# A change to a kernel

A Trainium2 kernel in raw Bass. Each change is traced through the code before it is run; then its result is given, and at the end why.

## The inputs

From the reference program:

~~~python
kernel_name = 'mk_early_fusion_embed_d1_tok_img1024_r4_f1084b'
~~~

The reference program's inputs, by name, type and shape:

~~~text
x: float32 [8, 3, 256, 256]
x_txt: int32 [8, 128]
L0_tok_scharr: float32 [2, 1, 3, 3]
L0_txt_base_weight: float32 [256, 8000]
L0_txt_lora_A: float32 [8000, 16]
L0_txt_lora_B: float32 [16, 256]
L0_attn_w_qkv: float32 [768, 256]
L0_attn_w_out: float32 [256, 256]
L0_ffn_router_DE: float32 [256, 8]
L0_ffn_w1_eDF: float32 [8, 256, 704]
L0_ffn_w3_eDF: float32 [8, 256, 704]
L0_ffn_w2_eFD: float32 [8, 704, 256]
L0_ffn_ws1_DF: float32 [256, 704]
L0_ffn_ws3_DF: float32 [256, 704]
L0_ffn_ws2_FD: float32 [704, 256]
~~~

## The kernel

This version passes the check below. Parts that the changes do not touch are left out, as marked.

~~~python
from contextlib import ExitStack
import concourse.bass as bass
from concourse import mybir
ALU = mybir.AluOpType
ACT = mybir.ActivationFunctionType
AX = mybir.AxisListType
F32 = mybir.dt.float32
F32R = mybir.dt.float32r
BF16 = mybir.dt.bfloat16
I32 = mybir.dt.int32
P = 128
# ... lines 12 to 37 stand in the diff
    (24, "v", 0, 1), (24, "v", 1, 1), (24, "v", 2, 1),
]
BANK = {(what, n): i % 3 for i, (_, what, n, _) in enumerate(USES)}
PROLOGUE = [("loraT", 0), ("loraT", 1), ("lora", 0), ("lora", 1), ("lora", 2), ("lora", 3),
            ("xT", 0), ("xT", 1), ("qk", 0), ("qk", 2), ("qk", 1), ("qk", 3), ("shift", 0),
# ... lines 43 to 45 left out
PLACE = {("qk", 0): 0, ("qk", 2): 1, ("qk", 1): 2, ("qk", 3): 3}
HALVES = 24
class Signal:
    def __init__(self, sem, per, by=1):
        self.sem, self.per, self.by = sem, per, by
    def at(self, batch, n=None):
        return (batch * self.per + (self.per if n is None else n + 1)) * self.by
def embed_block_moe_kernel(nc, x, x_txt, scharr, base_rows, lora_A, lora_B, w_qkvT, w_outT, router,
                           w1, w3, w2, ws1, ws3, ws2, out):
    NB, C, IMG, D = x.shape
    TXT = x_txt.shape[1]
    TOK = IMG + TXT
    NT = TOK // P
    HEADS = 16
# ... lines 60 to 64 left out
    DC = D // P
    G = 4
    NG = HEADS // G
# ... lines 68 to 78 left out
    with ctx:
        def sb(name, shape, dt, scope=ctx):
            return scope.enter_context(nc.sbuf_tensor(name, shape, dt))
        def ps(name, shape, dt):
            return ctx.enter_context(nc.psum_tensor(name, shape, dt))
        def signal(name, per, by=1):
            return Signal(ctx.enter_context(nc.semaphore(name)), per, by)
# ... lines 86 to 88 left out
        sm_ps = ps("sm_ps", [P, 2, 512], F32)
# ... lines 90 to 93 left out
        before = sb("before", [P, P], BF16)
# ... lines 95 to 105 left out
        at = [0]
# ... lines 107 to 113 left out
        probs_room = room(3 * G * TOK)
        probs = probs_room.rearrange("p (s g t) -> p s g t", s=3, g=G)
        at[0] = 0
# ... lines 117 to 124 left out
        gray = sb("gray", [P, 4, D + 2], F32)
# ... lines 126 to 130 left out
        xT = [sb(f"xT_{s}", [P, DC, TOK], F32R) for s in ("high", "low")]
# ... lines 132 to 135 left out
        tanh = sb("tanh", [P, 2, TOK], F32)
        half_u = sb("half_u", [P, TOK], F32)
        rest = sb("rest", [P, 2, TOK], F32)
        attn = sb("attn", [P, NT, D], F32)
        ot = sb("ot", [P, TOK], F32)
# ... lines 141 to 147 stand in the diff
        rden = sb("rden", [P, NT, G], F32)
        best = sb("best", [P, NT], F32)
        gate = sb("gate", [P, NT], F32)
        wqkv = [sb(f"wqkv_{s}", [P, DC, 3 * D], F32R) for s in ("high", "low")]
        wo = [sb(f"wo_{s}", [P, DC, D], F32R) for s in ("high", "low")]
# ... lines 153 to 159 left out
        sp_passed, pool_passed, dve_passed, pe_passed, act_passed = (
# ... lines 161 to 168 left out
        x_loaded = signal("x_loaded", 1, 16)
        picture0_step = sem("picture0_step")
        gray_begun = signal("gray_begun", 1)
        product_made = signal("product_made", 18)
        product_added = signal("product_added", 18)
# ... lines 174 to 180 left out
        KINDS = {"attn_back": 4, "shift": 4, "xT": 2, "attnT": 2, "qk": 4, "proj": 3, "x2T": 2,
                 "router": 1, "gate": 6, "up": 6, "down": 3, "v": 3, "loraT": 2, "lora": 4}
        made = {k: signal(f"{k}_made", n) for k, n in KINDS.items()}
        taken = {k: signal(f"{k}_taken", n) for k, n in KINDS.items()}
        high = {k: signal(f"{k}_high", KINDS[k]) for k in ("xT", "attnT", "x2T", "qk")}
        tanh_made = signal("tanh_made", 6)
        mid_high = signal("mid_high", 6)
        mid_low = signal("mid_low", 6)
        part2_made = signal("part2_made", 4)
        parts_made = signal("parts_made", 4)
        parts_out = signal("parts_out", 4, 16)
# ... lines 192 to 198 stand in the diff
        st_made = signal("st_made", 12 * NG)
        exp_made = signal("exp_made", 12 * NG)
        pv_made = signal("pv_made", 12)
        ot_copied = signal("ot_copied", 4)
        rden_made = signal("rden_made", 4)
# ... lines 204 to 242 left out
        midT_e = [a[:, :, :].rearrange("p c t -> p (c t)") for a in xT]
# ... lines 244 to 275 left out
        SPLIT_AT = {q + 1: f for q, what, f, _ in USES if what == "up"}
# ... lines 277 to 279 left out
        def uses_of(phase):
            if phase == "prologue":
                return [(None, what, n, 1) for what, n in PROLOGUE]
            front, back, core_ = phase != NB - 1 and phase != "end", phase != 0, phase != "end"
            return [u for u in USES if {1: front, 0: core_, -1: back}[u[3]]]
# ... lines 285 to 306 left out
        def head_rows(g):
            return g // 2, (g % 2) * G * DH
        block = ctx.enter_context(nc.Block())
        @block.sync
        def _(sp):
            def load_x(b):
                if isinstance(b, int) and b == 1:
                    sp.wait_ge(picture0_step, 3)
                elif not isinstance(b, int) or b > 1:
                    sp.wait_ge(product_made.sem, product_made.at(b - 2, 1))
# ... lines 317 to 326 left out
            def write_parts(b, tiles):
                if tiles[0] == 0 and not (isinstance(b, int) and b == 0):
                    for g in range(NG):
                        sp.wait_ge(stack_in[g].sem, stack_in[g].at(b - 1))
                for m in tiles:
                    sp.wait_ge(parts_made.sem, parts_made.at(b, PLACE["qk", m]))
                    sp.dma_start(parts_dram[:, m].rearrange("a p t -> p a t"), parts[:, :, m, :]
                                 ).then_inc(parts_out.sem, 16)
            def load_stack(b, g):
                sp.wait_ge(parts_out.sem, parts_out.at(b, 1 if g == 0 else None))
                sp.sem_inc(sp_passed, 1)
# ... lines 338 to 340 left out
                for i, (pq, pk) in enumerate(PARTS):
                    for dst, part, tile in ((q_st, pq, m), (k_st, pk, 2 + m)):
                        sp.dma_start(dst[DH * i:DH * i + DH, G * g:G * g + G, :],
                                     parts_dram[part, tile, row:row + G * DH, :]
                                     .rearrange("(h d) t -> d h t", d=DH)).then_inc(stack_in[g].sem, 16)
            def send_shift(b, g):
                sp.wait_ge(taken["shift"].sem, taken["shift"].at(b, g))
                sp.dma_start(shift_dram[:, G * g:G * g + G, :], shift_T[:, :]).then_inc(shift_out.sem, 16)
            def bring_shift(b, g):
                sp.wait_ge(shift_out.sem, shift_out.at(b, g))
                for a in range(3):
                    sp.dma_start(q_st[KROWS + a:KROWS + a + 1, G * g:G * g + G, :],
                                 shift_dram[a:a + 1, G * g:G * g + G, :]).then_inc(shift_in[g].sem, 16)
# ... lines 354 to 361 left out
            def store_out(b):
                sp.wait_ge(taken["down"].sem, taken["down"].at(b))
# ... lines 364 to 402 left out
            def body(j, front, back, conv, load, carry):
# ... lines 404 to 412 left out
                if front:
# ... lines 414 to 417 left out
                if front:
                    write_parts(f, (1, 3))
                send_shift(j, 3)
                if front:
# ... lines 422 to 425 left out
                if front:
# ... lines 427 to 445 left out
            for e in range(3):
                load_expert(e)
                if e:
                    sp.wait_ge(expert_in[(e - 1) % 2], 64 * ((e - 1) // 2 + 1))
                    sp.sem_inc(expert_ready, 1)
# ... lines 451 to 454 left out
            for e in range(3, E):
# ... lines 456 to 459 left out
                sp.sem_inc(expert_ready, 1)
            sp.wait_ge(expert_in[(E - 1) % 2], 64 * ((E - 1) // 2 + 1))
            sp.sem_inc(expert_ready, 1)
        @block.gpsimd
        def _(pool):
# ... lines 465 to 481 left out
            def add_product(b, n):
                pool.wait_ge(product_made.sem, product_made.at(b - 1, n))
# ... lines 484 to 487 left out
            def norm_scale(which, b):
                pool.wait_ge(ln_aggr[which].sem, ln_aggr[which].at(b))
                pool.sem_inc(pool_passed, 1)
# ... lines 491 to 495 left out
            def low_mid(b, f):
                n = FT[f]
                pool.wait_ge(mid_high.sem, mid_high.at(b, f))
                nc.gpsimd.tensor_tensor(mid[1][0:n, f, :], mid_f[0:n, f % 2, :], mid[0][0:n, f, :].bitcast(F32),
                                        ALU.subtract).then_inc(mid_low.sem, 1)
            def part3(b, m):
                n = PLACE["qk", m]
# ... lines 503 to 508 stand in the diff
                                             bass.IndirectOffsetOnAxis(ids[:, b:b + 1], 0)).then_inc(lora_in, 16)
            for b in range(NB):
                nc.gpsimd.indirect_dma_start(h[:, NT * b + 2, :], None, base_rows[:, :],
                                             bass.IndirectOffsetOnAxis(ids[:, b:b + 1], 0)).then_inc(text_in, 16)
# ... lines 513 to 516 left out
            assert made_n[0] == CORE_CONSTS
            norm_scale(0, 0)
            for n in range(2):
                add_product(1, n)
            for m in (0, 2, 1, 3):
# ... lines 522 to 527 stand in the diff
            const(nc.gpsimd.iota(iota_k[:, :], [[P, COLS]], base=0, channel_multiplier=0, allow_small_or_imprecise_dtypes=True))
            const(nc.gpsimd.memset(lower_e[:, :, :], 1.0))
            pool.wait_ge(consts_made, made_n[0])
            const(nc.gpsimd.affine_select(out=lower_e[:, :, :], in_=lower_e[:, :, :], compare_op=ALU.is_gt, fill=0.0,
                                          base=0, pattern=[[1, E], [-1, E]], channel_multiplier=0))
# ... lines 533 to 544 stand in the diff
                    if q in SPLIT_AT and back:
                        low_mid(b, SPLIT_AT[q])
                    for n in range(18):
                        if PRODUCT_AT[n] == q and conv:
# ... lines 549 to 554 stand in the diff
            body(NB - 2, True, True, False)
            body(NB - 1, False, True, False)
            norm_scale(1, NB - 1)
            for f in range(NF):
                low_mid(NB - 1, f)
# ... lines 560 to 563 left out
            def pick_slots(k, i, n):
                nc.gpsimd.tensor_copy(slot_i[:, i:i + 1], slot_of[:, bass.ds(k, 1)]).then_inc(slot_picked, 1)
                pool.wait_ge(slot_picked, n)
                pool.sem_inc(pool_passed, 1)
            def scatter(k, i, n):
# ... lines 569 to 572 left out
                pool.sem_inc(pool_passed, 1)
# ... lines 574 to 603 left out
            pool.wait_ge(row_out[0], 16 * (TILES // 2 + 1))
            pool.wait_ge(row_out[1], 16 * (TILES // 2))
        @block.scalar
        def _(act):
            def begin_gray(b):
# ... lines 609 to 614 stand in the diff
                if not (isinstance(b, int) and b == 1 and n < 2):
                    act.wait_ge(product_added.sem, product_added.at(b - 1, n - 2))
                if n < 2:
                    act.wait_ge(gray_begun.sem, gray_begun.at(b - 1))
                    nc.scalar.activation(product[:, n % 2], x_in[:, n + 1], ACT.Copy, scale=GRAY[n + 1]
                                         ).then_inc(product_made.sem, 1)
                else:
                    f, k = divmod(n - 2, 8)
                    nc.scalar.activation(product[:, n % 2], gray_rows(k + 1), ACT.Copy, scale=taps[:, f, k + 1:k + 2]
                                         ).then_inc(product_made.sem, 1)
# ... lines 625 to 631 left out
            def exps(j, step, half):
                for hh in (2 * half, 2 * half + 1):
                    act.wait_ge(st_made.sem, st_made.at(j, 4 * step + hh))
                    if not (isinstance(j, int) and j == 0 and step < 3):
                        act.wait_ge(pv_made.sem, pv_made.at(j, step - 3))
                    nc.scalar.activation(probs[:, step % 3, hh, :], st_ps[:, hh % 2, 0:TOK], ACT.Exp,
                                         scale=DH ** -0.5).then_inc(exp_made.sem, 1)
            def copy_high(kind, n, b, dst):
                act.wait_ge(made[kind].sem, made[kind].at(b, n))
                nc.scalar.activation(dst[0][:, n, :], bank(kind, n)[:, 0:TOK], ACT.Copy).then_inc(high[kind].sem, 1)
            def copy_ot(j, g):
                act.wait_ge(pv_made.sem, pv_made.at(j, 3 * g + 2))
                if not (isinstance(j, int) and j == 0 and g == 0):
                    act.wait_ge(made["attn_back"].sem, made["attn_back"].at(j, g - 1))
                nc.scalar.activation(ot[:, :], pv_ps[:, 0:TOK], ACT.Copy).then_inc(ot_copied.sem, 1)
            def copy_shift(b, g):
                act.wait_ge(made["shift"].sem, made["shift"].at(b, g))
                if not (isinstance(b, int) and b == 0 and g == 0):
                    act.wait_ge(shift_out.sem, shift_out.at(b, g - 1))
                nc.scalar.activation(shift_T[:, :], bank("shift", g).bitcast(BF16)[0:3 * G, 0:TOK], ACT.Copy
                                     ).then_inc(taken["shift"].sem, 1)
            def part1(b, m):
                n = PLACE["qk", m]
                act.wait_ge(made["qk"].sem, made["qk"].at(b, n))
                if not (isinstance(b, int) and b == 0):
                    act.wait_ge(parts_out.sem, parts_out.at(b - 1))
                nc.scalar.activation(parts[:, 0, m, :], bank("qk", m)[:, 0:TOK], ACT.Copy).then_inc(high["qk"].sem, 1)
            def part2(b, m):
                n = PLACE["qk", m]
                act.wait_ge(taken["qk"].sem, taken["qk"].at(b, n))
                nc.scalar.activation(parts[:, 1, m, :], rest[:, n % 2, :], ACT.Copy).then_inc(part2_made.sem, 1)
            def copy_v(b, t):
                act.wait_ge(made["v"].sem, made["v"].at(b, t))
# ... lines 665 to 668 left out
            def tanh_of(b, f):
                act.wait_ge(made["gate"].sem, made["gate"].at(b, f))
                act.wait_ge(taken["gate"].sem, taken["gate"].at(b, f - 2) if f >= 2 else taken["gate"].at(b - 1))
                n = FT[f]
                nc.scalar.activation(tanh[0:n, f % 2, :], bank("gate", f)[0:n, 0:TOK], ACT.Tanh, scale=0.5
                                     ).then_inc(tanh_made.sem, 1)
            def high_mid(b, f):
                act.wait_ge(taken["up"].sem, taken["up"].at(b, f))
                if not (isinstance(b, int) and b == 0):
                    act.wait_ge(made["down"].sem, made["down"].at(b - 1))
                n = FT[f]
                nc.scalar.activation(mid[0][0:n, f, :], mid_f[0:n, f % 2, :], ACT.Copy).then_inc(mid_high.sem, 1)
            def gate_exponential(b):
# ... lines 682 to 684 left out
                nc.scalar.activation(gate[:, :], best[:, :], ACT.Exp, scale=-1.0).then_inc(gate_exp.sem, 1)
            act.wait_ge(taps_halved, 1)
            for n in range(2):
                act.wait_ge(made["loraT"].sem, n + 1)
# ... lines 689 to 693 left out
            for n in range(2):
                copy_high("xT", n, 0, xT)
# ... lines 696 to 707 left out
            def body(j, front, back, conv, end=False):
                f, b, c = j + 1, j - 1, j + 2
                for q in range(HALVES):
# ... lines 711 to 714 left out
                    for at_q, what, n, _ in USES:
                        if at_q == q - 1 and what == "qk" and front:
                            part2(f, n)
                    for at_q, what, n, ahead in USES:
                        if at_q != q or not {1: front, 0: not end, -1: back}[ahead]:
                            continue
                        if what == "shift":
                            copy_shift(j + ahead, n)
                        elif what == "xT":
                            copy_high("xT", n, f, xT)
                        elif what == "attnT":
                            if n == 0 and not (isinstance(b, int) and b == 0):
                                act.wait_ge(made["up"].sem, made["up"].at(b - 1))
                            copy_high("attnT", n, b, attnT)
                        elif what == "x2T":
                            if n == 0:
                                act.wait_ge(made["proj"].sem, made["proj"].at(b))
                            copy_high("x2T", n, b, x2T)
                        elif what == "qk":
                            part1(f, n)
                        elif what == "router":
                            act.wait_ge(router_made.sem, router_made.at(b))
                            if not (isinstance(b, int) and b == 0):
                                act.wait_ge(taken["up"].sem, taken["up"].at(b - 1))
                            nc.scalar.activation(router_T, bank("router", 0)[0:E, 0:TOK], ACT.Copy
                                                 ).then_inc(router_copied.sem, 1)
                        elif what == "gate":
# ... lines 742 to 755 left out
                if front:
# ... lines 757 to 780 left out
            def e_split_w2(k, i):
# ... lines 782 to 785 left out
                act.sem_inc(act_passed, 1)
# ... lines 787 to 819 left out
        def _(dve):
            V = nc.vector
            dve.wait_ge(ids_in, 16)
            V.tensor_scalar(ids_n[:, :], ids[:, :], 0, VOCAB, ALU.is_lt, ALU.mult).then_inc(ids_step, 1)
# ... lines 824 to 828 left out
            def split(dst, src, loaded, count):
# ... lines 830 to 833 left out
                V.tensor_tensor(dst[1], src, dst[0].bitcast(F32), ALU.subtract).then_inc(w_split, 1)
            def as3(room_, c):
                return room_.rearrange("p (c n) -> p c n", c=c)
            def edges(b, filters=range(2)):
                for f in filters:
# ... lines 839 to 842 left out
                    V.scalar_tensor_tensor(out=edge[:, f], in0=edge[:, f], scalar=-1.0, in1=edge[:, f],
                                           op0=ALU.mult, op1=ALU.max).then_inc(edge_step.sem, 1)
# ... lines 845 to 848 left out
            def norm_stats(which, b, tiles=range(NT)):
                if not (isinstance(b, int) and b == 0):
                    dve.wait_ge(ln_done[which].sem, ln_done[which].at(b - 1))
                dve.sem_inc(dve_passed, 1)
# ... lines 853 to 855 left out
            def norm_aggr(which, b):
                dve.wait_ge(ln_stats[which].sem, ln_stats[which].at(b))
                dve.sem_inc(dve_passed, 1)
                for t in range(NT):
                    V.bn_aggr(mv[:, which, t, :], stats[:, which, t, :]).then_inc(ln_aggr[which].sem, 1)
            def norm_apply(which, b, dst, tiles=range(NT)):
                dve.wait_ge(ln_rstd[which].sem, ln_rstd[which].at(b))
                for t in tiles:
                    V.tensor_scalar(dst[:, t, :], h[:, bass.ds(b * NT + t, 1), :].rearrange("p a d -> p (a d)"),
                                    mv[:, which, t, 0:1], rstd[:, which, t:t + 1], ALU.subtract, ALU.mult
                                    ).then_inc(ln_done[which].sem, 1)
            def low_part(kind, n, b, dst):
                dve.wait_ge(high[kind].sem, high[kind].at(b, n))
                V.tensor_tensor(dst[1][:, n, :], bank(kind, n)[:, 0:TOK], dst[0][:, n, :].bitcast(F32), ALU.subtract
                                ).then_inc(taken[kind].sem, 1)
            def rest_of(b, m):
                n = PLACE["qk", m]
                dve.wait_ge(high["qk"].sem, high["qk"].at(b, n))
                if not (isinstance(b, int) and b == 0 and n < 2):
                    dve.wait_ge(parts_made.sem, parts_made.at(b, n - 2))
                V.tensor_tensor(rest[:, n % 2, :], bank("qk", m)[:, 0:TOK], parts[:, 0, m, :], ALU.subtract
                                ).then_inc(taken["qk"].sem, 1)
# ... lines 878 to 900 stand in the diff
                    dve.wait_ge(taken["attn_back"].sem, taken["attn_back"].at(j, g - 1))
                rows = bank("attn_back", g)[:, 0:NT * P].rearrange("p (t h d) -> p t h d", t=NT, h=G)
                V.reciprocal(rden[:, :, :], rows[:, :, :, DH]).then_inc(rden_made.sem, 1)
                dve.wait_ge(rden_made.sem, rden_made.at(j, g))
                V.tensor_tensor(attn[:, :, G * DH * g:G * DH * (g + 1)].rearrange("p t (h d) -> p t h d", h=G),
                                rows[:, :, :, 0:DH], rden[:, :, :].unsqueeze(3).to_broadcast([P, NT, G, DH]), ALU.mult
                                ).then_inc(taken["attn_back"].sem, 1)
            def add_to_rows(kind, b, t):
                dve.wait_ge(made[kind].sem, made[kind].at(b, t))
                row = h[:, bass.ds(b * NT + t, 1), :].rearrange("p a d -> p (a d)")
                V.tensor_tensor(row, bank(kind, t)[:, 0:D], row, ALU.add).then_inc(taken[kind].sem, 1)
            def take_scores(b):
                dve.wait_ge(made["router"].sem, made["router"].at(b))
# ... lines 914 to 917 left out
                dve.sem_inc(dve_passed, 1)
                V.reduce_max(best[:, :], scores8[:, bass.ds(b * NT, NT), :], axis=AX.X).then_inc(best_found.sem, 1)
            def gate_rows(b):
                dve.wait_ge(gate_exp.sem, gate_exp.at(b))
                V.tensor_scalar(gate[:, :], gate[:, :], 1.0, None, ALU.add).then_inc(gate_step.sem, 1)
                dve.wait_ge(gate_step.sem, gate_step.at(b, 0))
                V.reciprocal(gate[:, :], gate[:, :]).then_inc(gate_step.sem, 1)
                dve.wait_ge(gate_step.sem, gate_step.at(b, 1))
                for t in range(NT):
                    V.tensor_scalar(xn2[:, t, :], xn2[:, t, :], gate[:, t:t + 1], None, ALU.mult
                                    ).then_inc(gated_made.sem, 1)
            def double_silu(b, f):
                n = FT[f]
                dve.wait_ge(tanh_made.sem, tanh_made.at(b, f))
                if not (isinstance(b, int) and b == 0 and f == 0):
                    dve.wait_ge(taken["up"].sem, taken["up"].at(b, f - 1))
                V.scalar_tensor_tensor(out=half_u[0:n, :], in0=tanh[0:n, f % 2, :], scalar=1.0,
                                       in1=bank("gate", f)[0:n, 0:TOK], op0=ALU.add, op1=ALU.mult
                                       ).then_inc(taken["gate"].sem, 1)
            def middle(b, f):
                n = FT[f]
                dve.wait_ge(taken["gate"].sem, taken["gate"].at(b, f))
                dve.wait_ge(made["up"].sem, made["up"].at(b, f))
                dve.wait_ge(mid_low.sem, mid_low.at(b, f - 2) if f >= 2 else mid_low.at(b - 1))
                V.scalar_tensor_tensor(out=mid_f[0:n, f % 2, :], in0=half_u[0:n, :], scalar=0.5,
                                       in1=bank("up", f)[0:n, 0:TOK], op0=ALU.mult, op1=ALU.mult
                                       ).then_inc(taken["up"].sem, 1)
# ... lines 945 to 950 left out
            V.tensor_scalar(taps[:, :, :], taps[:, :, :], 0.5, None, ALU.mult).then_inc(taps_halved, 1)
# ... lines 952 to 955 left out
            pic_step(V.tensor_scalar(middle_rows, x_in[:, 0], GRAY[0], None, ALU.mult))
            for i in (1, 2):
                pic_step(V.scalar_tensor_tensor(out=middle_rows, in0=x_in[:, i], scalar=GRAY[i], in1=middle_rows,
                                                op0=ALU.mult, op1=ALU.add))
            split([w[:, :, :] for w in wqkv], as3(raw[0][:, 0:DC * 3 * D], DC), 0, 16)
            for n in range(2):
                for k in range(9):
                    if n == 0 and k == 0:
                        dve.wait_ge(halo_in.sem, halo_in.at(0))
                    if k == 0:
                        pic_step(V.tensor_scalar(edge[:, n], gray_rows(0), taps[:, n, 0:1], None, ALU.mult))
                    else:
                        pic_step(V.scalar_tensor_tensor(out=edge[:, n], in0=gray_rows(k), scalar=taps[:, n, k:k + 1],
                                                        in1=edge[:, n], op0=ALU.mult, op1=ALU.add))
# ... lines 970 to 974 left out
            def add_lora(n):
                dve.wait_ge(made["lora"].sem, n + 1)
# ... lines 977 to 987 left out
            for n in range(2):
                low_part("xT", n, 0, xT)
            for m in (0, 2, 1, 3):
                rest_of(0, m)
            split([w[:, :, :] for w in wg], as3(raw[0][:, 0:DC * F], DC), 2, 16)
            split([w[:, :, :] for w in wu], as3(raw[1][:, 0:DC * F], DC), 3, 16)
# ... lines 994 to 1000 stand in the diff
            assert splits[0] == SPLITS
            edges(1)
            dve.wait_ge(edge_step.sem, edge_step.at(1))
            norm_stats(0, 1)
            norm_aggr(0, 1)
# ... lines 1006 to 1014 left out
            def choose_experts():
                dve.wait_ge(consts_made, CONSTS)
                step(V.reduce_max(top, scores8[:, :, :], axis=AX.X))
                step(V.tensor_tensor(rt_a, scores8[:, :, :], top.unsqueeze(2).to_broadcast([P, COLS, E]), ALU.is_equal))
                iota_eb = iota_e[:, :].unsqueeze(1).to_broadcast([P, COLS, E])
                step(V.tensor_tensor(rt_a, rt_a, iota_eb, ALU.mult))
                step(V.tensor_reduce(top, rt_a, axis=AX.X, op=ALU.min))
                V.tensor_tensor(onehot, iota_eb, top.unsqueeze(2).to_broadcast([P, COLS, E]), ALU.is_equal
                                ).then_inc(onehot_made, 1)
            def count_tiles():
                dve.wait_ge(rank_made, 1)
                step(V.tensor_copy(count, sm_ps[:, 1, 0:E]))
                step(V.tensor_tensor(rt_e24, count.unsqueeze(2).to_broadcast([P, E, COLS]),
                                     iota_k[:, :].unsqueeze(1).to_broadcast([P, E, COLS]), ALU.is_gt))
                step(V.tensor_reduce(tiles, rt_e24, axis=AX.X, op=ALU.add))
                step(V.tensor_tensor(rt_ee, lower_e[:, :, :], tiles.unsqueeze(1).to_broadcast([P, E, E]), ALU.mult))
                step(V.tensor_reduce(base, rt_ee, axis=AX.X, op=ALU.add))
                step(V.tensor_tensor(last, base, tiles, ALU.add))
            def serve_tiles():
# ... lines 1034 to 1036 left out
                step(V.tensor_reduce(expert, rt_te, axis=AX.X, op=ALU.add))
                step(V.tensor_scalar(expert, expert, float(E - 1), None, ALU.min))
                step(V.tensor_scalar(three, expert, 3.0, -3.0, ALU.is_ge, ALU.mult))
                step(V.tensor_tensor(place, expert, three, ALU.add))
                step(V.tensor_scalar(three, expert, 6.0, -3.0, ALU.is_ge, ALU.mult))
# ... lines 1042 to 1045 left out
            def find_slots():
                step(V.scalar_tensor_tensor(out=rt_a, in0=base.unsqueeze(1).to_broadcast([P, COLS, E]), scalar=float(P),
                                            in1=sm_ps[:, 0, 0:COLS * E].rearrange("p (c e) -> p c e", c=COLS),
                                            op0=ALU.mult, op1=ALU.add))
                step(V.tensor_tensor(rt_a, rt_a, onehot, ALU.mult))
                step(V.tensor_reduce(top, rt_a, axis=AX.X, op=ALU.add))
# ... lines 1052 to 1056 left out
            def tokens_by_tile():
# ... lines 1058 to 1064 left out
                for i in range(2):
                    V.tensor_tensor(tile_val[:, :, i, :], tile_hot,
                                    rt_b[:, 64 + 32 * i:64 + 32 * i + COLS].unsqueeze(2).to_broadcast([P, COLS, TILES]),
                                    ALU.mult).then_inc(slot_cols, 1)
# ... lines 1069 to 1074 left out
            def finish_slots():
                dve.wait_ge(slots_read, COLS)
                step(V.tensor_copy(rt_b[:, 0:TILES], st_ps[:, 0, TILES:2 * TILES]))
                step(V.scalar_tensor_tensor(out=rt_b[:, 32:32 + TILES], in0=st_ps[:, 0, 0:TILES], scalar=64.0,
                                            in1=rt_b[:, 0:TILES], op0=ALU.mult, op1=ALU.add))
                V.tensor_scalar(slot_of[:, :], rt_b[:, 32:32 + TILES], float(NTOK), None, ALU.add).then_inc(routed, 1)
            def body(j, front, back, conv, end=False):
                f, b, c = j + 1, j - 1, j + 2
                for q in range(HALVES):
                    g, i = [(j, 2), (j, 3), (f, 0), (f, 1)][q // 6], 2 * (q % 6)
# ... lines 1085 to 1092 stand in the diff
                        norm_apply(1, b, xn2)
                    if q == 10 and back:
                        take_scores(b)
                    for at_q, what, n, ahead in USES:
                        if at_q != q or not {1: front, 0: not end, -1: back}[ahead]:
                            continue
                        if what == "attn_back":
                            normalise(j + ahead, n)
                        elif what == "xT":
                            low_part("xT", n, f, xT)
                        elif what == "attnT":
                            low_part("attnT", n, b, attnT)
                        elif what == "qk":
# ... lines 1106 to 1114 left out
                        elif what == "gate":
# ... lines 1116 to 1118 left out
                        elif what == "up":
                            middle(b, n)
                        elif what == "down":
                            add_to_rows("down", b, n)
# ... lines 1123 to 1156 left out
            def e_middle(k):
                dve.wait_ge(e_tanh, k + 1)
                V.scalar_tensor_tensor(out=u_e, in0=tanh_e, scalar=1.0, in1=st_ps[:, :, 0:HF],
                                       op0=ALU.add, op1=ALU.mult).then_inc(e_u, 1)
# ... lines 1161 to 1164 left out
                V.scalar_tensor_tensor(out=mid_e, in0=u_e, scalar=0.5, in1=sm_ps[:, :, 0:HF],
                                       op0=ALU.mult, op1=ALU.mult).then_inc(e_mid, 1)
            def e_mid_transposed(k):
                if not (isinstance(k, int) and k == 0):
                    dve.wait_ge(e_down, k)
                for n, (rows, cols, src) in enumerate(MIDT_BLOCKS):
                    dve.wait_ge(e_midT_high, 3 * k + (1 if n == 0 else 3))
                    V.tensor_tensor(midT_e[1][0:rows, cols], src, midT_e[0][0:rows, cols].bitcast(F32), ALU.subtract
                                    ).then_inc(e_midT_low, 1)
            def e_split_w2(k, i):
                place = dve.value_load(route_i[0:1, bass.ds(k + TILES, 1)], min_val=0, max_val=2)
                for n, (rows, f) in enumerate(W2_BLOCKS):
                    dve.wait_ge(e_w2_high, 2 * k + n + 1)
                    V.tensor_tensor(w2_e[i][1][0:rows, f, :], w2_raw(rows, place, f),
                                    w2_e[i][0][0:rows, f, :].bitcast(F32), ALU.subtract).then_inc(e_w2_low, 1)
# ... lines 1180 to 1188 left out
        def _(pe):
# ... lines 1190 to 1195 left out
            def transposes(phase, j, kind, n, b, src, c):
# ... lines 1197 to 1200 left out
                last.then_inc(made[kind].sem, 1)
            def project_qk(phase, j, b, m):
                wait_bank(pe, phase, j, "qk", m)
                pe.wait_ge(taken["xT"].sem, taken["xT"].at(b))
                three_passes(bank("qk", m)[:, 0:TOK],
                             [([w[:, c, m * P:(m + 1) * P] for w in wqkv], [a[:, c, :] for a in xT]) for c in range(DC)]
                             ).then_inc(made["qk"].sem, 1)
            def project_v(phase, j, b, t):
                wait_bank(pe, phase, j, "v", t)
                three_passes(bank("v", t)[:, 0:D],
                             [([a[:, c, t * P:(t + 1) * P] for a in xT], [w[:, c, 2 * D:3 * D] for w in wqkv])
                              for c in range(DC)]).then_inc(made["v"].sem, 1)
            def search_scores(b, g, i):
                hh, t = divmod(i, NT)
# ... lines 1215 to 1217 left out
                if not (isinstance(b, int) and b == 0 and n < 2):
                    pe.wait_ge(smax_found.sem, smax_found.at(b, n - 2))
                MM(sm_ps[:, n % 2, 0:TOK], q_st[0:KROWS, G * g + hh, t * P:(t + 1) * P], k_st[0:KROWS, G * g + hh, :],
                   start=True, stop=True).then_inc(smax_made.sem, 1)
            def transpose_shift(phase, j, b, g):
                wait_bank(pe, phase, j, "shift", g)
                pe.wait_ge(shift_split.sem, shift_split.at(b, g))
                dst = bank("shift", g).bitcast(BF16)
                for t in range(NT):
                    last = nc.tensor.transpose(dst[0:3 * G, t * P:(t + 1) * P],
                                               shift_p[:, t, :, :].rearrange("p a h -> p (a h)"), identb[:, :])
                last.then_inc(made["shift"].sem, 1)
            def scores(j, step, half):
# ... lines 1231 to 1233 left out
                for hh in (2 * half, 2 * half + 1):
                    n = 4 * step + hh
                    if not (isinstance(j, int) and j == 0 and n < 2):
                        pe.wait_ge(exp_made.sem, exp_made.at(j, n - 2))
                    MM(st_ps[:, hh % 2, 0:TOK], k_st[0:KROWS + 3, G * g + hh, kc * P:(kc + 1) * P],
                       q_st[0:KROWS + 3, G * g + hh, :], start=True, stop=True).then_inc(st_made.sem, 1)
            def weigh_values(j, step):
# ... lines 1241 to 1246 left out
                for hh in range(G):
                    last = MM(pv_ps[2 * DH * hh:2 * DH * (hh + 1), 0:TOK], v_sb[:, kc, G * g + hh, :],
                              probs[:, step % 3, hh, :], start=(kc == 0), stop=(kc == NT - 1))
                last.then_inc(pv_made.sem, 1)
            def transpose_back(phase, j, b, g):
                wait_bank(pe, phase, j, "attn_back", g)
                pe.wait_ge(ot_copied.sem, ot_copied.at(b, g))
                for t in range(NT):
                    last = nc.tensor.transpose(bank("attn_back", g)[:, t * P:(t + 1) * P], ot[:, t * P:(t + 1) * P],
                                               ident[:, :])
                last.then_inc(made["attn_back"].sem, 1)
            def project_out(phase, j, b, t):
                wait_bank(pe, phase, j, "proj", t)
                pe.wait_ge(taken["attnT"].sem, taken["attnT"].at(b))
                three_passes(bank("proj", t)[:, 0:D],
                             [([a[:, c, t * P:(t + 1) * P] for a in attnT], [w[:, c, :] for w in wo])
                              for c in range(DC)]).then_inc(made["proj"].sem, 1)
# ... lines 1264 to 1269 left out
            def turn_scores(b):
                pe.wait_ge(router_copied.sem, router_copied.at(b))
                pe.sem_inc(pe_passed, 1)
# ... lines 1273 to 1275 left out
                last.then_inc(made["router"].sem, 1)
            def shared_up(phase, j, b, f, kind, w):
                wait_bank(pe, phase, j, kind, f)
                three_passes(bank(kind, f)[0:FT[f], 0:TOK],
                             [([a[:, c, f * P:f * P + FT[f]] for a in w], [a[:, c, :] for a in x2T])
                              for c in range(DC)]).then_inc(made[kind].sem, 1)
            def shared_down(phase, j, b, t):
                wait_bank(pe, phase, j, "down", t)
# ... lines 1284 to 1286 left out
                three_passes(bank("down", t)[:, 0:D], pairs[:-1], stop=False)
                pe.wait_ge(mid_low.sem, mid_low.at(b))
                three_passes(bank("down", t)[:, 0:D], pairs[-1:], start=False).then_inc(made["down"].sem, 1)
            def rank_tokens():
                pe.wait_ge(onehot_made, 1)
                hot = onehot.rearrange("p c e -> p (c e)")
                MM(sm_ps[:, 0, 0:COLS * E], before[:, :], hot, start=True, stop=False)
                for c in range(1, COLS):
                    MM(sm_ps[:, 0, c * E:COLS * E], onesb[:, :], hot[:, 0:(COLS - c) * E], start=False,
                       stop=(c == COLS - 1))
                for c in range(COLS):
                    last = MM(sm_ps[:, 1, 0:E], onesb[:, :], hot[:, c * E:(c + 1) * E], start=(c == 0),
# ... lines 1299 to 1308 left out
            for n in range(2):
# ... lines 1310 to 1312 left out
                last.then_inc(made["loraT"].sem, 1)
            for n in range(4):
# ... lines 1315 to 1321 left out
                last.then_inc(made["lora"].sem, 1)
            pe.wait_ge(w_split, 1)
            pe.wait_ge(ln_done[0].sem, ln_done[0].at(0))
            for c in range(DC):
                transposes("prologue", -1, "xT", c, 0, xn, c)
# ... lines 1327 to 1337 left out
            def body(phase, j, front, back, end=False):
                f, b = j + 1, j - 1
                for q in range(HALVES + 1):
# ... lines 1341 to 1347 left out
                    if not end and not tail and (q < 12 or front):
# ... lines 1349 to 1353 left out
                    for at_q, what, n, ahead in USES:
                        if at_q != q or not {1: front, 0: not end, -1: back}[ahead]:
                            continue
                        if what == "attn_back":
                            transpose_back(phase, j, j + ahead, n)
                        elif what == "shift":
                            transpose_shift(phase, j, j + ahead, n)
                        elif what == "xT":
                            pe.wait_ge(ln_done[0].sem, ln_done[0].at(f))
                            transposes(phase, j, "xT", n, f, xn, n)
                        elif what == "attnT":
                            pe.wait_ge(taken["attn_back"].sem, taken["attn_back"].at(b))
# ... lines 1366 to 1369 left out
                        elif what == "qk":
# ... lines 1371 to 1377 left out
                        elif what == "gate":
                            shared_up(phase, j, b, n, "gate", wg)
                        elif what == "up":
                            shared_up(phase, j, b, n, "up", wu)
                        elif what == "down":
# ... lines 1383 to 1413 left out
            def e_up_products(k, place):
                if not (isinstance(k, int) and k == 0):
                    pe.wait_ge(e_mid, k)
                e_wide(wx[1], sm_ps, place).then_inc(e_up, 1)
# ... lines 1418 to 1481 left out
~~~

## The check

Each version is built for the chip and then run in the instruction-level simulator with its race detector on. The run must end, and the outputs must be finite and agree with the reference within bounds. A version can fail by a data race, a semaphore race, a deadlock, NaN or inf, wrong values, a read of memory that it has not written, or a refusal by the build. The simulator fills memory that was never written with NaN and refuses most reads of bytes that still belong to an earlier tile. The race detector takes semaphore waits and drains, with what follows from them, as order. Queue order serves between TensorE's matmuls and transposes, except in the row-tile case below; on another engine it does not order a compute instruction's write after an earlier compute instruction's read, whatever the distance. It also counts as data races, when nothing orders them, two engines on one PSUM bank and 32-partition quadrant, reads included; two matmuls from different row tiles of one tiling mode into one bank and quadrant; and two Pool instructions in which different Q7 cores both read or both write the same 16 partitions, the cores being counted from each operand's start partition. A wait on an engine's compute instruction covers its earlier compute instructions. Most reads of SBUF or PSUM bytes last written under another tensor's name are refused, padding included.

## Change 1, to the kernel above

~~~diff
--- before.py
+++ after.py
@@ -12,26 +12,25 @@
 EPS = 1e-5
 GRAY = (0.2989, 0.587, 0.114)
 USES = [
-    (0, "attn_back", 3, -1), (0, "shift", 1, 0),
-    (1, "xT", 0, 1), (1, "xT", 1, 1),
+    (0, "attn_back", 3, -1),
+    (1, "shift", 1, 0), (1, "xT", 0, 1), (1, "xT", 1, 1),
     (2, "attnT", 0, -1), (2, "attnT", 1, -1),
     (3, "qk", 0, 1),
     (4, "qk", 2, 1), (4, "proj", 0, -1),
     (5, "proj", 1, -1), (5, "proj", 2, -1),
-    (6, "shift", 2, 0),
-    (7, "qk", 1, 1),
+    (7, "shift", 2, 0), (7, "qk", 1, 1),
     (8, "attn_back", 0, 0), (8, "x2T", 0, -1), (8, "x2T", 1, -1),
     (9, "router", 0, -1), (9, "qk", 3, 1),
     (10, "gate", 0, -1),
     (11, "up", 0, -1),
-    (12, "shift", 3, 0), (12, "gate", 1, -1),
-    (13, "up", 1, -1), (13, "gate", 2, -1),
+    (12, "gate", 1, -1),
+    (13, "shift", 3, 0), (13, "up", 1, -1), (13, "gate", 2, -1),
     (14, "attn_back", 1, 0), (14, "up", 2, -1),
     (15, "gate", 3, -1), (15, "up", 3, -1),
     (16, "gate", 4, -1),
     (17, "up", 4, -1), (17, "gate", 5, -1),
-    (18, "shift", 0, 1), (18, "up", 5, -1),
-    (19, "down", 0, -1),
+    (18, "up", 5, -1),
+    (19, "shift", 0, 1), (19, "down", 0, -1),
     (20, "attn_back", 2, 0),
     (21, "down", 1, -1),
     (23, "down", 2, -1),
@@ -141,7 +140,7 @@
         stats = sb("stats", [P, 2, NT, 6], F32)
         mv = sb("mv", [P, 2, NT, 2], F32)
         rstd = sb("rstd", [P, 2, NT], F32)
-        smax = sb("smax", [P, NT, G], F32)
+        smax = sb("smax", [P, 2, NT, G], F32)
         smax_r = sb("smax_r", [P, NT, G], F32)
         shift_p = sb("shift_p", [P, NT, 3, G], BF16)
         shift_T = sb("shift_T", [3 * G, TOK], BF16)
@@ -192,7 +191,7 @@
         stack_in = [signal(f"stack_in{g}", 12, 16) for g in range(NG)]
         smax_made = signal("smax_made", 12 * NG)
         smax_found = signal("smax_found", 12 * NG)
-        shift_step = signal("shift_step", 3 * NG)
+        shift_step = signal("shift_step", 4 * NG)
         shift_split = signal("shift_split", NG)
         shift_out = signal("shift_out", NG, 16)
         shift_in = [signal(f"shift_in{g}", 3, 16) for g in range(NG)]
@@ -503,6 +502,23 @@
                 pool.wait_ge(part2_made.sem, part2_made.at(b, n))
                 nc.gpsimd.tensor_tensor(parts[:, 2, m, :], rest[:, n % 2, :], parts[:, 1, m, :], ALU.subtract
                                         ).then_inc(parts_made.sem, 1)
+            def split_shift(b, g):
+                pool.wait_ge(smax_found.sem, smax_found.at(b, 12 * g + 11))
+                if not (isinstance(b, int) and b == 0 and g == 0):
+                    pool.wait_ge(made["shift"].sem, made["shift"].at(b, g - 1))
+                pool.sem_inc(pool_passed, 1)
+                largest = smax[:, g % 2, :, :]
+                nc.gpsimd.tensor_scalar(shift_p[:, :, 0, :], largest, -1.0, None, ALU.mult).then_inc(shift_step.sem, 1)
+                nc.gpsimd.tensor_scalar(smax_r[:, :, :], largest, -1.0, None, ALU.mult).then_inc(shift_step.sem, 1)
+                pool.wait_ge(shift_step.sem, shift_step.at(b, 4 * g + 1))
+                nc.gpsimd.tensor_tensor(smax_r[:, :, :], smax_r[:, :, :], shift_p[:, :, 0, :], ALU.subtract
+                                        ).then_inc(shift_step.sem, 1)
+                pool.wait_ge(shift_step.sem, shift_step.at(b, 4 * g + 2))
+                pool.sem_inc(pool_passed, 1)
+                nc.gpsimd.tensor_copy(shift_p[:, :, 1, :], smax_r[:, :, :]).then_inc(shift_step.sem, 1)
+                pool.wait_ge(shift_step.sem, shift_step.at(b, 4 * g + 3))
+                nc.gpsimd.tensor_tensor(shift_p[:, :, 2, :], smax_r[:, :, :], shift_p[:, :, 1, :], ALU.subtract
+                                        ).then_inc(shift_split.sem, 1)
             pool.wait_ge(ids_step, 3)
             for b in range(NB):
                 nc.gpsimd.indirect_dma_start(lora_a[:, b, :], None, lora_A[:, :],
@@ -522,6 +538,8 @@
                 part3(0, m)
             for n in range(2, 18):
                 add_product(1, n)
+                if n == 11:
+                    split_shift(0, 0)
             const(nc.gpsimd.iota(iota_p[:, :], [[1, P]], base=0, channel_multiplier=0, allow_small_or_imprecise_dtypes=True))
             const(nc.gpsimd.iota(iota_t[:, :], [[1, TILES]], base=0, channel_multiplier=0, allow_small_or_imprecise_dtypes=True))
             const(nc.gpsimd.iota(iota_e[:, :], [[1, E]], base=-E, channel_multiplier=0, allow_small_or_imprecise_dtypes=True))
@@ -533,12 +551,17 @@
             const(nc.gpsimd.iota(token[:, :, 0:2], [[TOK, NB], [1, 2]], base=-NTOK, channel_multiplier=2))
             const(nc.gpsimd.iota(token[:, :, 2:3], [[TOK, NB]], base=IMG - NTOK, channel_multiplier=1))
             assert made_n[0] == CONSTS
+            split_shift(0, 1)
             norm_scale(0, 1)
             def body(j, front, back, conv):
                 b, c = j - 1, j + 2
                 for q in range(HALVES):
                     if q == 6 and back:
                         norm_scale(1, b)
+                    if q in (6, 12):
+                        split_shift(j, q // 6 + 1)
+                    if q == 18 and front:
+                        split_shift(j + 1, 0)
                     for at_q, what, n, _ in USES:
                         if at_q == q - 1 and what == "qk" and front:
                             part3(j + 1, n)
@@ -549,6 +572,8 @@
                             add_product(c, n)
                     if q == 21 and conv:
                         norm_scale(0, c)
+                if front:
+                    split_shift(j + 1, 1)
             body(0, True, False, True)
             with pool.Fori(1, NB - 2) as j:
                 body(j, True, True, True)
@@ -609,6 +634,8 @@
                 act.wait_ge(x_loaded.sem, x_loaded.at(b))
                 if isinstance(b, int) and b == 1:
                     act.wait_ge(picture0_step, PICTURE0)
+                else:
+                    act.wait_ge(product_made.sem, product_made.at(b - 2))
                 nc.scalar.activation(gray[:, 1:3, 1:D + 1], x_in[:, 0], ACT.Copy, scale=GRAY[0]
                                      ).then_inc(gray_begun.sem, 1)
             def make_product(b, n):
@@ -878,23 +905,10 @@
             def maxima(b, g, i):
                 hh, t = divmod(i, NT)
                 n = 12 * g + i
-                if i == 0 and not (isinstance(b, int) and b == 0 and g == 0):
-                    dve.wait_ge(shift_split.sem, shift_split.at(b, g - 1))
+                if i == 0 and not (isinstance(b, int) and b == 0 and g < 2):
+                    dve.wait_ge(shift_split.sem, shift_split.at(b, g - 2))
                 dve.wait_ge(smax_made.sem, smax_made.at(b, n))
-                V.reduce_max(smax[:, t, hh:hh + 1], sm_ps[:, n % 2, 0:TOK], axis=AX.X).then_inc(smax_found.sem, 1)
-            def split_shift(b, g):
-                dve.wait_ge(smax_found.sem, smax_found.at(b, 12 * g + 11))
-                if not (isinstance(b, int) and b == 0 and g == 0):
-                    dve.wait_ge(made["shift"].sem, made["shift"].at(b, g - 1))
-                V.tensor_scalar(shift_p[:, :, 0, :], smax[:, :, :], -1.0, None, ALU.mult).then_inc(shift_step.sem, 1)
-                dve.wait_ge(shift_step.sem, shift_step.at(b, 3 * g))
-                V.scalar_tensor_tensor(out=smax_r[:, :, :], in0=smax[:, :, :], scalar=-1.0, in1=shift_p[:, :, 0, :],
-                                       op0=ALU.mult, op1=ALU.subtract).then_inc(shift_step.sem, 1)
-                dve.wait_ge(shift_step.sem, shift_step.at(b, 3 * g + 1))
-                V.tensor_copy(shift_p[:, :, 1, :], smax_r[:, :, :]).then_inc(shift_step.sem, 1)
-                dve.wait_ge(shift_step.sem, shift_step.at(b, 3 * g + 2))
-                V.tensor_tensor(shift_p[:, :, 2, :], smax_r[:, :, :], shift_p[:, :, 1, :], ALU.subtract
-                                ).then_inc(shift_split.sem, 1)
+                V.reduce_max(smax[:, g % 2, t, hh:hh + 1], sm_ps[:, n % 2, 0:TOK], axis=AX.X).then_inc(smax_found.sem, 1)
             def normalise(j, g):
                 dve.wait_ge(made["attn_back"].sem, made["attn_back"].at(j, g))
                 if not (isinstance(j, int) and j == 0 and g == 0):
@@ -994,7 +1008,6 @@
             for g in range(2):
                 for i in range(12):
                     maxima(0, g, i)
-                split_shift(0, g)
                 if g == 0:
                     split([w[:, 0:NF - 1, :] for w in wd], as3(raw[0][:, 0:(NF - 1) * D], NF - 1), 4, 32)
                     split([w[0:FT[-1], NF - 1, :] for w in wd], raw[0][0:FT[-1], (NF - 1) * D:NF * D], 4, 32)
@@ -1085,8 +1098,6 @@
                     if not end and (q < 12 or front):
                         maxima(g[0], g[1], i)
                         maxima(g[0], g[1], i + 1)
-                        if i == 10:
-                            split_shift(*g)
                     if q == 7 and back:
                         if not (isinstance(b, int) and b == 0):
                             dve.wait_ge(gated_out.sem, gated_out.at(b - 1))
~~~

### Trace

1. The hunks, in order.
- USES: the four "shift" uses move from q = 0, 6, 12, 18 to 1, 7, 13, 19. This touches BANK and `wait_bank`.
- `smax` grows to [P, 2, NT, G] and is indexed by `g % 2`.
- `shift_step` goes from per 3·NG to per 4·NG = 16 (NG = 16 // 4 = 4).
- New Pool `split_shift`: reads `smax`, writes `smax_r` and `shift_p`, waits on `smax_found`, `made["shift"]` and `shift_step`, increments `shift_step` and `shift_split`.
- Pool prologue: `split_shift(0, 0)` after `add_product(1, 11)`, `split_shift(0, 1)` after the consts.
- Pool body: splits at q = 6, 12, 18 and at the end.
- ACT `begin_gray`: new wait on `product_made.at(b - 2)`.
- DVE `maxima`: waits on split g − 2 and writes `smax[:, g % 2]`; the DVE `split_shift` and its calls are removed.

2. Does BANK change? It follows the list index modulo 3. Old order: attn_back3, shift1, xT0…; proj2, shift2, qk1; up0, shift3, gate1, up1; gate5, shift0, up5, down0. New order: the first two runs are unchanged; up0, gate1, shift3, up1; gate5, up5, shift0, down0. So shift3 trades banks with gate1 and shift0 with up5. Within the full list each use from the fourth on still follows the use three places before it in its bank. `wait_bank` is left out. PROLOGUE places ("shift", 0) in an order of its own, and whether its predecessor in the new bank is computed or fixed cannot be seen.

3. `shift_step` counts. Each call makes four increments; `at(b, n)` = 16b + n + 1. For b = 0, g = 0 the waits are 2, 3, 4: after both multiplies, after the subtract, after the copy. For b = 0, g = 3 they are 14, 15, 16. For b = 1, g = 0 they are 18, 19, 20. Only Pool increments it, and each wait equals everything issued so far, so no other increment can meet it.

4. Split order on Pool: (0,0), (0,1), then body j gives (j,2) at q = 6, (j,3) at q = 12, (j+1,0) at q = 18, (j+1,1) at the end. The last body, front False, gives (NB−1,2) and (NB−1,3). That is four per batch in ascending order, matching `shift_split` per NG and the DVE table `[(j, 2), (j, 3), (f, 0), (f, 1)]`.

5. Hazards inside and between splits. `smax_r` is written by the second multiply. Its last readers are the previous call's copy (covered by that call's wait at 4g + 3) and its final subtract. That subtract increments `shift_split`; PE waits `shift_split.at(b, g)` before the transposes that increment `made["shift"]`; Pool waits `made["shift"].at(b, g - 1)`. The chain orders the write after the read, and the same wait protects `shift_p` against PE's reads. For g = 0, `at(b, -1)` = 4b, the last shift of b − 1.

6. The two multiplies have no wait between them. Both read `largest` from partition 0 over 128 partitions, so the same core reads the same 16 partitions in each. Their outputs are different tensors, also from partition 0. The Trainium skill, "GPSIMD Engine Reference", assigns core k partitions 16k to 16k+15 and warns about reads of another core's writes; every such read here has a wait. Neighbouring `part3` and `add_product` use `parts`, `rest` and picture tiles; the printed `part3` starts at partition 0.

7. `smax` slots. The first maxima of group g wait `shift_split.at(b, g - 2)` = 4b + g − 1. For (0,2) that is 1, split (0,0), the reader of slot 0. For (1,0) it is 3, split (0,2), slot 0. For (1,1) it is 4, split (0,3), slot 1. That wait is on the call's last instruction, which followed the wait on both multiplies. Successive groups now write different slots, and all 12 (t, hh) cells are written before `smax_found.at(b, 12g + 11)`. No unwritten cell is read.

8. Removed waits. The DVE lost `smax_found.at(b, 12g+11)`, `made["shift"].at(b, g-1)` and its own step waits. In the old code ACT's `copy_shift` waited on PE, which waited on the DVE split; ACT and PE still sit behind all maxima of the group through Pool. What the DVE no longer waits for directly is PE's shift g − 1 and its own last maxima before the split. `low_part`, `rest_of`, `normalise`, `middle` and `add_to_rows` each print their own waits. The `split` of `wd` after group 0 reuses `raw[0]` by `loaded` and `count`, in lines left out.

9. Deadlock in the body? Split (j,2) at Pool q = 6 needs DVE q = 5 and PE shift 1 at q = 1. PE needs it at q = 7. Ahead of it on Pool stands `norm_scale(1, b)`, waiting on DVE statistics after proj 2 at q = 5, which DVE consumes at q = 7. Split (j,3) at q = 12 needs DVE q = 11; `low_mid(b, 0)` follows it, and DVE needs that only at `middle(b, 2)`, q = 14. Split (j+1,0) at q = 18 needs DVE q = 17; `middle(b, 4)` at q = 17 needs `mid_low` 2, issued at Pool q = 15. `low_mid(b, 4)` comes after the split, needed at "down". The end split needs DVE q = 23 and shift (f,0) at PE q = 19; all Pool work of body j precedes it. No cycle appears. The SP waits on `taken["shift"]` and the `shift_in` waits in `scores` are mostly left out; the shifts arrive one half later, and `scores` of group g ahead of shift g on PE would close a cycle. attn_back 1 at q = 14 and 2 at q = 20 put group 2 near q = 12 to 18 and group 1 near 6 to 12, well after shifts 2 (q = 7) and 1 (q = 1).

10. Deadlock in the prologue? `split_shift(0, 0)` stands after product 11 and needs the 12 maxima of group 0. DVE runs `edges(1)`, the consumer of the remaining products, after the maxima. ACT may block on `copy_shift(0, 0)` or on `make_product(1, n)`, which needs `product_added` n − 2; products up to 13 can be made before the split. A cycle would need products past 11 added before the maxima, or ACT's `copy_shift` placed before product 11; the ACT prologue order is left out. `split_shift(0, 1)` needs PE's prologue shift 0, which depends only on split (0,0).

11. `begin_gray` overwrites `gray`, read by ACT's own products of the previous picture. `make_product(b, n)` counts at batch b − 1, so picture b − 1 is `at(b - 2)`: b = 2 gives 18, all products of picture 1. These are ACT's own earlier instructions. The call sites are left out. The wait replaces an order that the old DVE chain gave, which shows that such chains existed, and others in unprinted lines remain possible.

12. Legality and values. All new operands are SBUF; Pool already runs a mixed F32 and BF16 `tensor_tensor` in `part3`'s form. The arithmetic is the same: −smax − bf16(−smax), then the same split. `smax` grows by NT·G·4 = 48 bytes.

13. No printed line gives a certain fault. The riskiest new access is the write of `smax_r` and `shift_p` at the head of a split, closed by `pool.wait_ge(made["shift"].sem, made["shift"].at(b, g - 1))`. The residual risk is an order lost with the DVE waits of step 8, then a prologue cycle. The forecast is a pass.

Verdict before the run: it passes the check (chance of passing: 62 in 100).

### Result

The version passed the check.

## Why change 1 passed

A near version failed with a data race:

~~~text
RaceCondition: Single-core race (core 0)
WRITE(gray) without proper synchronization with prior op READ(gray) which is Activation instruction #33, but this WRITE is only synchronized with Activation instructions through #32.
Prior Instruction I-1702 : ACT Activation wait:S[product_added]>=15 out=[dt.float32@product_set:[[1024, 128], [1, 512]]] in=[dt.float32@gray_set+517:[[1032, 128], [258, 2], [1, 256]], 0, dt.float32@taps_set+16:[[18, 128], [1, 1]], 0] func=ActivationFunctionType.Copy  update:S[product_made]++1
[cut]
~~~

From that version to this one:

~~~diff
--- before.py
+++ after.py
@@ -635,4 +635,6 @@
                 if isinstance(b, int) and b == 1:
                     act.wait_ge(picture0_step, PICTURE0)
+                else:
+                    act.wait_ge(product_made.sem, product_made.at(b - 2))
                 nc.scalar.activation(gray[:, 1:3, 1:D + 1], x_in[:, 0], ACT.Copy, scale=GRAY[0]
                                      ).then_inc(gray_begun.sem, 1)
~~~

The exposed place is `begin_gray`, whose ACT write to `gray` follows ACT's own reads of `gray` in `make_product`. The check's rule decides it: outside TensorE, queue order does not order a compute instruction's write after an earlier compute instruction's read.

I-1702 decodes to `make_product(1, 16)`. `taps_set+16` is f = 1, k + 1 = 7, so n − 2 = 14, and `product_added.at(0, 14)` = 15 matches `product_added>=15`. The message does not name the writer. The repair adds one wait in `begin_gray` alone and the race is gone, which points to `begin_gray`; a read of picture 1 makes it `begin_gray(2)`. Product 17 waits for `product_added` 16, which Pool raises after its wait on product 15. That fits "through #32", with product 16 as #33, and leaves products 16 and 17 unordered.

The added `act.wait_ge(product_made.sem, product_made.at(b - 2))` gives 18 for b = 2 and covers both. The printed wait in `load_x(2)`, `product_made.at(0, 1)` = 2, covers neither.

The original kernel passed without the line, so some longer chain of waits ordered these accesses there. It was likely lost when the split moved to Pool and the shift uses moved, but its links are not printed.

The Trainium skill, "PSUM — Partial Sum Buffer", calls the ScalarE queue strict FIFO. It does not say whether such a write can overtake an earlier read; on a chip this is not run.

The trace in hindsight. One clause is too strong: step 10 says that PE's prologue shift 0 depends only on split (0,0), but the printed `transpose_shift` also calls `wait_bank`. Step 11 decided the case: it named the `gray` overwrite and computed 18 for b = 2. Step 13 ranked `smax_r` and `shift_p` as the riskiest access, while the only failure shown lay at `gray`. The counts in steps 3, 5, 7, 9 and 10 recompute as given.

Step 11's "an order that the old DVE chain gave" was a guess that no printed line confirms. Step 12 assumed the dtype of `parts`, which is not printed. Steps 2, 8, 9 and 10 rested on left-out lines: `wait_bank`, `split`, the SP waits and the ACT prologue. The result settles these for the simulator: no bank conflict, lost order, cycle or build refusal.

To carry over. When work moves to another engine or a later step in a raw Bass kernel, check buffers the move does not touch, where one non-TensorE engine overwrites what it read earlier. Compute which of those reads the writer's waits reach, including the last two of a double-buffered series.
